# A change to a kernel

A Trainium2 kernel in raw Bass. Each change is traced through the code before it is run; then its result is given, and at the end why.

## The inputs

From the reference program:

~~~python
kernel_name = 'mk_seq_postln_d1_jaxref_r2_db3043'
_drawn_inputs = setup_inputs
def setup_inputs(seed: int=0):
    np.random.seed(seed)
    _w = jnp.asarray
    def _L0_attn_setup():
        import jax, jax.numpy as jnp
        import numpy as np
        import math
        D_MODEL = 512
        NHEAD = 16
        M = 128
        D_K = D_MODEL // NHEAD
        EPS = 1e-06
        def create_orf(key, d_k, m):
            k1, k2 = jax.random.split(key)
            n_blocks = math.ceil(m / d_k)
            blocks = jax.random.normal(k1, (n_blocks, d_k, d_k), dtype=jnp.float32)
            q, _ = jnp.linalg.qr(blocks)
            scale = jnp.linalg.norm(jax.random.normal(k2, (m, d_k), dtype=jnp.float32), axis=1)
            return scale[:, None] * q.reshape(-1, d_k)[:m]
        def feature_map(x, orf):
            m, d_k = orf.shape
            proj = x @ orf.T / d_k ** 0.25
            norm = jnp.sum(x * x, axis=-1, keepdims=True) / (2.0 * math.sqrt(d_k))
            return (jnp.exp(proj - norm) + EPS) / math.sqrt(m)
        key = jax.random.key(seed)
        ks = jax.random.split(key, 10)
        s = 1.0 / math.sqrt(D_MODEL)
        inp = {'x': jax.random.normal(ks[0], (4, 2048, D_MODEL), dtype=jnp.float32)}
        names = ['q', 'k', 'v', 'o']
        for i, n in enumerate(names):
            inp[f'W{n}'] = jax.random.uniform(ks[1 + 2 * i], (D_MODEL, D_MODEL), dtype=jnp.float32, minval=-s, maxval=s)
            inp[f'b{n}'] = jax.random.uniform(ks[2 + 2 * i], (D_MODEL,), dtype=jnp.float32, minval=-s, maxval=s)
        inp['orf'] = create_orf(ks[9], D_K, M)
        return inp
    _L0_attn_in = _L0_attn_setup()
    def _L0_ffn_setup():
        import jax, jax.numpy as jnp
        import numpy as np
        EPS = 1e-05
        @jax.custom_vjp
        def ste_quantize(w):
            scale = jnp.maximum(jnp.mean(jnp.abs(w)), EPS)
            return jnp.clip(jnp.round(w / scale), -1.0, 1.0)
        def _ste_fwd(w):
            return (ste_quantize(w), None)
        def _ste_bwd(_, g):
            return (g,)
        ste_quantize.defvjp(_ste_fwd, _ste_bwd)
        key = jax.random.key(seed)
        k1, k2 = jax.random.split(key)
        x = jax.random.normal(k1, (8, 4096, 512), dtype=jnp.float32)
        weight = jax.random.normal(k2, (512, 512), dtype=jnp.float32) * 0.02
        return {'x': x, 'weight': weight}
    _L0_ffn_in = _L0_ffn_setup()
    _d = {'L0_attn_x': _L0_attn_in['x'], 'L0_attn_Wq': _L0_attn_in['Wq'], 'L0_attn_bq': _L0_attn_in['bq'], 'L0_attn_Wk': _L0_attn_in['Wk'], 'L0_attn_bk': _L0_attn_in['bk'], 'L0_attn_Wv': _L0_attn_in['Wv'], 'L0_attn_bv': _L0_attn_in['bv'], 'L0_attn_Wo': _L0_attn_in['Wo'], 'L0_attn_bo': _L0_attn_in['bo'], 'L0_attn_orf': _L0_attn_in['orf'], 'L0_ffn_weight': _L0_ffn_in['weight']}
    _x0 = _d['L0_attn_x']
    _d['L0_attn_x'] = jax.random.normal(jax.random.fold_in(jax.random.key(seed), 1), (8, 1024, 512), dtype=_x0.dtype)
    del _x0
    return _d
def setup_inputs(seed=0):
    import zlib
    import numpy as np
    out = dict(_drawn_inputs(seed))
    spreads = {}
    factors = {}
    for name, (base, spread) in spreads.items():
        noise = np.random.default_rng([zlib.crc32(name.encode()), seed]).standard_normal(out[name].shape)
        drawn = base * np.exp(spread * noise) if base else spread * noise
        out[name] = jnp.asarray(drawn.astype(out[name].dtype))
    for name, factor in factors.items():
        out[name] = (out[name] * factor).astype(out[name].dtype)
    return out
~~~

## The kernel

This version passes the check below. Parts that the changes do not touch are left out, as marked.

~~~python
import math
from contextlib import ExitStack
import concourse.bass as bass
from concourse import mybir
F32, F32R = mybir.dt.float32, mybir.dt.float32r
ACT, ALU = mybir.ActivationFunctionType, mybir.AluOpType
B, L, D, H, DH, M = 8, 1024, 512, 16, 32, 128
P = 128
KT = D // P
TT = L // P
HG = 4
NG = H // HG
NU = 2 * NG
HALF = L // 2
EPS, LN_EPS, W_EPS = 1e-6, 1e-5, 1e-5
C_EXP = DH ** -0.25
A_SQ = math.sqrt(1.0 / (2.0 * math.sqrt(DH)) / C_EXP)
QK = 3 * DH + 2
WARM = 24
KK = 2 * DH + 4
def sums_on_pe(b, g):
    return b + 1 == B and g + 1 == NG
def is_key(u):
    return u % 2 == 0
def unit_stages(b, u):
    g = u // 2
    def later(k):
        n = NU * b + u + k
        return (n // NU, n % NU) if n < NU * B else None
    def project(unit, h, part):
        return [("P", *unit, h, part)] if unit else []
    def take(kind, unit, h):
        return [(kind, *unit, h)] if unit else []
    def f(*tiles):
        return [("F", b, u, n) for n in tiles]
    def xt(*tiles):
        return [("XT", b + 1, t) for t in tiles] if b + 1 < B else []
    two, three = later(2), later(3)
# ... lines 39 to 41 left out
    lift = [("LIFT", *two), ("NL", *two)] if two else []
    if is_key(u):
        st = [[("ST", b - 1, t)] if u == 0 and b else [] for t in (TT - 2, TT - 1)]
        half = [("G", b, g, r) for r in range(4)]
# ... lines 46 to 92 left out
def last_output_stages(b):
    def o(t, *chunks):
        return [("OK", b, t, k) for k in chunks or range(KT)]
    g = NG - 1
    seq = o(3) + [("R", b, g, 1, 0), ("AG", b, g, 1, 0), ("YT", b, 0), ("LN", b, 3), ("Y", b, 1)]
    seq += [("A", b, 5)] + o(4, 0, 1, 2) + [("YT", b, 1), ("FF", b, 0), ("R", b, g, 1, 1), ("AG", b, g, 1, 1), ("Y", b, 2)]
    seq += [("A", b, 6), ("A", b, 7)]
    for t in range(4, TT):
        seq += o(t, 3) + [("LN", b, t)] + (o(t + 1, 0, 1, 2) if t + 1 < TT else []) + [("YT", b, t - 2), ("ST", b, t - 4), ("Y", b, t - 1), ("FF", b, t - 3)]
    seq += [("YT", b, TT - 2), ("ST", b, TT - 4), ("Y", b, TT - 1), ("FF", b, TT - 3), ("YT", b, TT - 1), ("FF", b, TT - 2)]
    return seq + [("ST", b, TT - 3), ("FF", b, TT - 1), ("ST", b, TT - 2), ("ST", b, TT - 1)]
# ... lines 104 to 107 left out
    def v(t):
        return [("V", b + 1, t)]
# ... lines 110 to 120 left out
def projected(u, h):
    return [("P", 0, u, h, 0), ("P", 0, u, h, 1), ("S", 0, u, h), ("L", 0, u, h), ("Q", 0, u, h)]
def first(kind, *tiles):
    return [(kind, 0, t) for t in tiles]
PROLOGUE = [("W", 0, 0, 0), ("W", 0, 0, 1)] + first("XT", 0) + [("W", 0, 0, 2), ("W", 0, 0, 3)] + first("LW", 1)
# ... lines 126 to 131 left out
SCHEDULE = list(PROLOGUE)
# ... lines 133 to 136 left out
RING = {"V": (0, 1), "P": (0, 1), "O": (0, 1), "FF": (0, 1), "F": (2, 3, 4), "YT": (2, 3, 4)}
def ring(stage):
    if stage[0] == "OK":
        return (0, 1) if stage[2] < 2 else (0, 1, 2, 3, 4)
    if stage[0] in ("YT", "FF") and stage[1] + 1 == B:
        return (0, 1, 2, 3, 4)
    return RING.get(stage[0])
def bank_uses(seq):
    at = {stage: n for n, stage in enumerate(seq)}
    last = [(-1, None)] * 5
# ... lines 147 to 165 left out
def attention_kernel(nc, x, xt, wq, wk, wv, wo, wff, bias, bo, orf, out):
# ... lines 167 to 170 left out
    with ctx:
        def sb(name, shape, dt=F32):
            return ctx.enter_context(nc.sbuf_tensor(name, shape, dt))
        def sem(name):
            return ctx.enter_context(nc.semaphore(name))
        XH, XL = sb("x_hi", [P, KT, L], F32R), sb("x_lo", [P, KT, L], F32R)
        VA = sb("values_then_attention", [P, TT, D])
        ST = sb("stacks", [P, 2, 4 * L], F32R)
        WH = {w: sb(f"W{w}_hi", [P, KT, D], F32R) for w in "qkvo"}
        WL = {w: sb(f"W{w}_lo", [P, KT, D], F32R) for w in "qkvo"}
        WT3 = sb("W_ternary", [P, KT, D], F32R)
        EH, EL = sb("unit_hi", [P, 2, L], F32R), sb("unit_lo", [P, 2, L], F32R)
        SQ = sb("squares", [P, L])
        FE = sb("features", [P, 8, HG, M + 1])
        XR, X4 = sb("rows", [P, 4, D]), sb("fifth_x", [P, D])
        BO = sb("out_bias", [P, D])
        ident = sb("ident", [P, P])
        WQS = sb("orf_query", [P, HG, M], F32R)
        MA = sb("orf_key_a", [P, 2 * M], F32R)
        MB = sb("orf_key_b", [P, 2, 2 * M], F32R)
        ones = sb("ones", [P, P])
        KVS = sb("kv_ksum", [P, 2, 2 * P])
        KVT = sb("kv_ksum_t", [P, 2 * P])
        TQ, NT = sb("squares_turned", [P, HALF]), sb("norms_turned", [P, DH])
        NN = sb("norm_rows", [P, 2, 2, DH], F32R)
        DR = sb("den", [P, 2, HALF])
        DT = sb("dens_turned", [P, 16 * (DH + 2)])
        cols = sb("cols", [P, 128])
        def col(a, n=1):
            return cols[:, a:a + n]
        BC, ABC, BVC = col(0, NU), col(NU, NU), col(2 * NU, KT)
        EPSL, EXPO, EV = col(21), col(22), col(23)
        NSUM = col(96, DH)
        SC, HS, NHS = col(25), col(26), col(27)
        RSUM, CC, WSUM = col(28, 2 * NG), col(36, 2 * NG), col(44, KT)
        turned = DT[:, :].rearrange("p (a c) -> p a c", c=DH + 2)
        by_token = [col(64 + 16 * h, 16) for h in range(2)]
        stats = sb("stats", [P, 2, 4, 12])
        def ln(kind, t, a, n=1):
            return stats[:, kind, t % 4, a:a + n]
        PS = [ctx.enter_context(nc.psum_tensor(f"ps{i}", [P, 512], F32)) for i in range(8)]
        ND, DN = PS[5:7], PS[7]
        class Signal:
            def __init__(self, name, per, credit=0, step=1):
                self.sem, self.per, self.credit, self.step = sem(name), per, credit, step
            def nth(self, batch, k):
                return (self.credit + k + batch * self.per) * self.step
# ... lines 218 to 220 left out
        t_o, t_yt, t_ff = Signal("o_done", TT), Signal("yt_done", TT), Signal("ff_done", TT, 1)
        a_xhi, a_v, a_p = Signal("x_hi_ready", TT), Signal("v_ready", TT), Signal("unit_hi_sq_ready", 4 * NU)
        a_exp, a_kc = Signal("features_ready", 8 * NU), Signal("kv_copied", 3 * NG)
        a_c = Signal("eps_sums_ready", 2 * NG)
        a_ahi = Signal("a_hi_ready", TT)
        a_y, a_yhi, a_out = Signal("y_ready", TT), Signal("y_hi_ready", TT), Signal("out_ready", TT)
        v_xlo, v_plo, v_n = Signal("x_lo_ready", 4, 4), Signal("unit_lo_ready", 2 * NU), Signal("norms_ready", 3 * NU, 2)
        v_sq, v_ns = Signal("squares_read", 2 * NU, 2), Signal("squares_summed", 2 * NU, 2)
        v_ks = Signal("features_added", 7 * NG)
        v_kvc = Signal("kv_ready", NG)
        v_dt, v_dr = Signal("den_turned", 2 * NG, 1), Signal("den_steps", 2 * 2 * NG)
        v_rc, v_a = Signal("reciprocal_ready", 2 * NG, 0, 2), Signal("attention_ready", 2 * NG, 2, 2)
        v_alo, v_ylo = Signal("a_lo_ready", TT, TT), Signal("y_lo_ready", TT, 2)
        v_ln = [Signal("ln1_steps", 3 * TT, 1), Signal("ln2_steps", 3 * TT, 4)]
        g_xlo = Signal("x_lo_ready_pool", 4)
        g_xb = Signal("x_plus_bias_ready", TT)
        a_ghi, v_glo = Signal("group_hi_ready", 0), Signal("group_lo_ready", 0)
        groups = [stage[2:] for stage in SCHEDULE if stage[0] == "AG"]
        g_ln = [Signal("ln1_scale_ready", 3 * TT), Signal("ln2_scale_ready", 3 * TT)]
        d_xl = [Signal(f"x_loaded{t}", 1, 0, 16) for t in range(TT)]
        d_xr = [Signal(f"rows_loaded{t}", 1, 0, 16) for t in range(TT)]
        d_st = [Signal(f"rows_stored{s}", TT // 4, 1, 16) for s in range(4)]
        def x_split(b, t):
            if b == 0:
                return v_xlo.sem, t + 1
            return (v_xlo.sem, v_xlo.nth(b, t + 1)) if t < 4 else (g_xlo.sem, g_xlo.nth(b - 1, t - 3))
        KEY_LIFTS, QUERY_LIFTS = 10, 12
        lifted = [Signal("keys_lifted", NG * KEY_LIFTS, 1, 16), Signal("queries_lifted", NG * QUERY_LIFTS, 1, 16)]
        KEY_NORMS, QUERY_NORMS = 4, 2
        n_lifted = [Signal("norms_lifted_even", NG * KEY_NORMS, 0, 16), Signal("norms_lifted_odd", NG * QUERY_NORMS, 0, 16)]
        def unit_lifted(eng, b, u):
            sig, count = lifted[u % 2], (KEY_LIFTS if is_key(u) else QUERY_LIFTS) * (u // 2 + 1)
            eng.wait_ge(sig.sem, sig.nth(b, count))
        def norms_lifted(eng, b, u):
            sig = n_lifted[u % 2]
            if b or u >= 0:
                eng.wait_ge(sig.sem, sig.nth(b, (KEY_NORMS if is_key(u) else QUERY_NORMS) * (u // 2 + 1)))
        s_ld, s_k, s_act, s_pool = (sem(n) for n in ("setup_loaded", "setup_consts", "setup_w_hi", "setup_ones"))
        s_wlo, s_chain, s_cols, s_orf = (sem(n) for n in ("setup_w_lo", "setup_chain", "setup_columns", "setup_orf"))
        s_bvo, s_bo, s_abs, s_sum, s_scale, s_tern = (sem(n) for n in (
            "setup_bias_product", "setup_bias", "setup_w_abs", "setup_w_sum", "setup_w_scale", "setup_ternary"))
        s_pin, s_bld, s_ones = sem("carries_a_wait"), sem("setup_bo_loaded"), sem("setup_ones_written")
        s_wv = [sem(f"setup_wv{k}") for k in range(KT)]
        s_w = [sem(f"setup_w_{w}") for w in "kqof"]
        staged_a = FE[:, 0:4].rearrange("p a h m -> p (a h m)")[:, 0:KT * D].rearrange("p (k o) -> p k o", k=KT)
        raw = {"v": staged_a, "k": XR[:, :, :], "q": staged_a, "o": XR[:, :, :]}
        raw_ff = XR[:, :, :]
        orf_t = DR[:, 1, 0:P]
        bv_rep = DR[:, 0, :]
        rounded = WT3[:, 0, 0:M]
        masks = KVS[:, 0:2, :].rearrange("p a (b m) -> p (a b) m", m=M)
        def x_stage(b, t):
            flat = (X4[:, :] if t == 4 else XR[:, t % 5, :]) if b else VA[:, t, :]
            return flat.rearrange("p (k c) -> p k c", k=KT)
        def normed(b, t):
            return XR[:, t % 4, :] if b + 1 < B else VA[:, t, :]
        last_hi, last_lo = (X[:, :, :].rearrange("p k (s d) -> p (k s) d", d=D) for X in (XH, XL))
        def group_tokens(g, at):
            t0, n = (4 * at[0], 4) if len(at) == 1 else (4 * at[0] + 2 * at[1], 2)
            return slice(t0, t0 + n), slice(P * g, P * (g + 1))
        def turned_rows(b, t):
            if b + 1 < B:
                return ST[:, 1, 2048:2560], ST[:, 1, 2560:3072]
            return last_hi[:, t, :], last_lo[:, t, :]
        def x_rows(t):
            return XR[:, t, :].rearrange("p (a m) -> p a m", a=HG) if t < 4 else FE[:, t - 4, :, 0:M]
# ... lines 287 to 299 left out
        BANKING = bank_uses(SCHEDULE)
        def steps():
            for stage, (bank, old) in zip(SCHEDULE, BANKING):
                ps = None if bank is None else PS[bank]
                yield stage[0], stage[1], stage[2:], ps, old
        block = ctx.enter_context(nc.Block())
        @block.sync
        def _(sp):
            def by_chunk(w):
                return w.rearrange("p (k o) -> p k o", k=KT)
            def load_x(b, t):
                sp.dma_start(x_stage(b, t), xt_tiles[b, t]).then_inc(d_xl[t].sem, 16)
            for k in range(KT):
                sp.dma_start(raw["v"][:, k, :], by_chunk(wv)[:, k, :]).then_inc(s_wv[k], 16)
                if k == 0:
                    load_x(0, 0)
            for t in range(1, 4):
                load_x(0, t)
            sp.dma_start(raw["k"], by_chunk(wk)).then_inc(s_w[0], 16)
            for t in range(4, TT):
                load_x(0, t)
            sp.dma_start(BO[:, :], bo.unsqueeze(0).broadcast_to([P, D])).then_inc(s_bld, 16)
            for sig in lifted:
                sp.sem_inc(sig.sem, sig.credit * sig.step)
            def wait(semaphore, value):
                sp.wait_ge(semaphore, value)
                sp.sem_inc(s_pin, 1)
            def load_rows(b, t):
                sp.dma_start(x_rows(t), x_tiles[b, t].rearrange("p (a m) -> p a m", a=HG)).then_inc(d_xr[t].sem, 16)
            for kind, b, at, _, _ in steps():
                if kind == "LW":
# ... lines 331 to 336 left out
                    dst, src = ((raw["q"], wq), (raw["o"], wo), (raw_ff, wff))[n - 1]
                    sp.dma_start(dst, by_chunk(src)).then_inc(s_w[n], 16)
                elif kind == "LX":
                    t = at[0]
# ... lines 341 to 350 left out
                elif kind == "LR":
                    t = at[0]
                    if t >= 4:
                        wait(t_gg.sem, t_gg.nth(b, 2 * NG))
                    elif b + 1 < B:
                        wait(*x_split(b + 1, t + 5 if t < 3 else t))
# ... lines 357 to 359 left out
                elif kind == "LIFT":
                    u = at[0]
                    slot = ST[:, u % 2, :].bitcast(F32)
                    hi, lo, sig = EH[:, u % 2, :].bitcast(F32), EL[:, u % 2, :].bitcast(F32), lifted[u % 2]
                    wait(t_f.sem, t_f.nth(b, 8 * (u - 1)))
                    wait(a_p.sem, a_p.nth(b, 4 * u + 3))
                    if u == 1:
                        wait(v_plo.sem, v_plo.nth(b, 2 * u + 2))
                        for h in (3, 0, 1, 2):
                            if h == 0:
                                wait(t_o.sem, t_o.nth(b, 0))
                            elif h == 2:
                                wait(t_ff.sem, t_ff.nth(b, 0))
                            c = slice(L * h, L * (h + 1))
                            for r, src in ((0, hi), (2 * DH, hi), (DH, lo)):
                                sp.dma_start(slot[r:r + DH, c], src[DH * h:DH * (h + 1), :]).then_inc(sig.sem, 16)
                        continue
                    for h in range(HG):
                        src = hi[DH * h:DH * (h + 1), :]
                        if is_key(u):
                            r, c = 2 * DH * (h % 2), L * (h // 2)
                            sp.dma_start(slot[r:r + DH, c:c + L], src).then_inc(sig.sem, 16)
                        else:
                            sp.dma_start(slot[0:DH, L * h:L * (h + 1)], src).then_inc(sig.sem, 16)
                            sp.dma_start(slot[2 * DH:3 * DH, L * h:L * (h + 1)], src).then_inc(sig.sem, 16)
                    if is_key(u):
                        for p in range(2):
                            sp.dma_start(slot[0:2 * DH, L * (2 + p):L * (3 + p)],
                                         hi[2 * DH * p:2 * DH * (p + 1), :]).then_inc(sig.sem, 16)
                    wait(v_plo.sem, v_plo.nth(b, 2 * u + 2))
                    for h in range(HG):
                        r, c = (2 * DH * (h % 2) + DH, L * (h // 2)) if is_key(u) else (DH, L * h)
                        sp.dma_start(slot[r:r + DH, c:c + L], lo[DH * h:DH * (h + 1), :]).then_inc(sig.sem, 16)
        @block.gpsimd
        def _(pool):
            filled = [1]
            def fill_where(t, base, pattern, cm, fill):
                pool.wait_ge(s_k, filled[0])
                filled[0] += 1
                nc.gpsimd.affine_select(out=t, in_=t, compare_op=ALU.not_equal, fill=fill, base=base,
                                        pattern=pattern, channel_multiplier=cm).then_inc(s_k, 1)
            nc.gpsimd.memset(ones[:, :], 1.0).then_inc(s_ones, 1)
            nc.gpsimd.memset(ident[:, :], 0.0)
            nc.gpsimd.memset(KVS[:, 0:2, :], 0.0)
            nc.gpsimd.memset(EXPO, -0.5)
            nc.gpsimd.memset(EPSL, EPS * L)
            for t in (WQS, MA, MB):
                last = nc.gpsimd.memset(t[:].bitcast(F32), 0.0)
            last.then_inc(s_k, 1)
            fill_where(ident[:, :], 0, [[-1, P]], 1, 1.0)
            k_rows = masks[2 * DH:KK].rearrange("p (a b) m -> p a b m", a=2)
            fill_where(k_rows, 0, [[0, 2], [-1, 2], [0, M]], 1, -1.0)
            fill_where(k_rows, -2, [[0, 2], [-1, 2], [0, M]], 1, -1.0)
            nc.gpsimd.memset(masks[3 * DH:QK], -1.0).then_inc(s_k, 1)
            pool.wait_ge(s_wlo, 12)
            nc.gpsimd.memset(FE[:, :, :, M:M + 1], 1.0).then_inc(s_pool, 1)
            def layer_scale(k, b, t):
                sig, n = g_ln[k], 3 * t
                pool.wait_ge(v_ln[k].sem, v_ln[k].nth(b, 3 * t + 3))
                nc.gpsimd.tensor_scalar(ln(k, t, 8), ln(k, t, 7), LN_EPS, None, ALU.add).then_inc(sig.sem, 1)
                pool.wait_ge(sig.sem, sig.nth(b, n + 1))
                nc.gpsimd.tensor_tensor(ln(k, t, 10), ln(k, t, 8), EXPO, ALU.pow).then_inc(sig.sem, 1)
                pool.wait_ge(sig.sem, sig.nth(b, n + 2))
                nc.gpsimd.tensor_scalar(ln(k, t, 11), ln(k, t, 6), ln(k, t, 10), -1.0, ALU.mult, ALU.mult).then_inc(sig.sem, 1)
            def wait(semaphore, value):
                pool.wait_ge(semaphore, value)
                pool.sem_inc(s_pin, 1)
            def lift_norms(b, u):
                slot = ST[:, u % 2, :].bitcast(F32)
                wait(t_f.sem, t_f.nth(b, 8 * (u - 1)))
                if u == 1:
                    wait(t_ff.sem, t_ff.nth(b, 0))
                wait(v_n.sem, v_n.nth(b, 3 * u + 3))
                for part in range(2):
                    if is_key(u):
                        for p in range(2):
                            row, c = 2 * DH + 2 * part, L * (2 + p)
                            pool.dma_start(slot[row:row + 2, c:c + L].rearrange("o (t c) -> o t c", c=DH),
                                           NN[2 * DH * p:2 * DH * (p + 1), u % 2, part, :].bitcast(F32))\
                                .then_inc(n_lifted[0].sem, 16)
                    else:
                        row = 3 * DH + part
                        pool.dma_start(slot[row:row + 1, :].rearrange("o (t c) -> o t c", c=DH),
                                       NN[:, u % 2, part, :].bitcast(F32)).then_inc(n_lifted[1].sem, 16)
            for kind, b, at, _, _ in steps():
                t = at[0] if at else 0
                if kind == "NL":
                    lift_norms(b, t)
                elif kind == "XT" and b and t >= 4:
                    c = slice(P * t, P * (t + 1))
                    pool.wait_ge(a_xhi.sem, a_xhi.nth(b, t + 1))
                    nc.gpsimd.tensor_tensor(XL[:, :, c], x_stage(b, t), XH[:, :, c].bitcast(F32),
                                            ALU.subtract).then_inc(g_xlo.sem, 1)
                elif kind == "A":
                    pool.wait_ge(d_xr[t].sem, d_xr[t].nth(b, 1))
                    if b + 1 == B and t < 2:
                        pool.wait_ge(v_kvc.sem, v_kvc.nth(b, NG))
                    elif b + 1 == B and t < 4:
                        pool.wait_ge(v_glo.sem, v_glo.nth(0, groups.index((NG - 1, 0, 1)) + 1))
                    if b == 0 and t == 0:
                        pool.wait_ge(s_bo, 1)
                    nc.gpsimd.tensor_tensor(x_rows(t), x_rows(t), BO[:, :].rearrange("p (a m) -> p a m", a=HG), ALU.add).then_inc(g_xb.sem, 1)
                elif kind == "LN":
                    layer_scale(0, b, t)
# ... lines 464 to 466 left out
        def _(act):
# ... lines 468 to 472 left out
            def split_hi(b, t):
                act.wait_ge(v_a.sem, v_a.nth(b, 6 + t // 4) + t % 4 // 2 + 1)
                if t < 2:
                    act.wait_ge(t_f.sem, t_f.nth(b, 8 * NU))
                else:
                    act.wait_ge(t_o.sem, t_o.nth(b, t - 1))
                nc.scalar.activation(ST[:, 1, D * (t % 2):D * (t % 2 + 1)], VA[:, t, :], ACT.Copy).then_inc(a_ahi.sem, 1)
            def apply_norm(k, b, t):
                act.wait_ge(g_ln[k].sem, g_ln[k].nth(b, 3 * t + 3))
                row = normed(b, t)
                nc.scalar.activation(row, row, ACT.Identity, scale=ln(k, t, 10), bias=ln(k, t, 11))\
                    .then_inc((a_y, a_out)[k].sem, 1)
            for kind, b, at, ps, _ in steps():
# ... lines 486 to 502 left out
                elif kind == "V":
                    act.wait_ge(t_v.sem, t_v.nth(b, u + 1))
                    act.wait_ge(v_alo.sem, v_alo.nth(b, u + 1 - TT))
                    nc.scalar.activation(VA[:, u, :], ps[:, :], ACT.Copy).then_inc(a_v.sem, 1)
                elif kind == "S":
                    h, half = at[1], slice(HALF * at[1], HALF * (at[1] + 1))
# ... lines 509 to 511 left out
                    if h == 0:
                        unit_lifted(act, b, u - 2)
                    nc.scalar.activation(EH[:, u % 2, half], ps[:, :], ACT.Identity, bias=BC[:, u:u + 1]).then_inc(a_p.sem, 1)
                    act.wait_ge(v_sq.sem, v_sq.nth(b, 2 * (u - 1) + h + 1))
                    nc.scalar.activation(SQ[:, half], ps[:, :], ACT.Square, bias=ABC[:, u:u + 1],
# ... lines 517 to 563 left out
                elif kind == "YT":
                    act.wait_ge(t_yt.sem, t_yt.nth(b, u + 1))
                    nc.scalar.activation(turned_rows(b, u)[0], ps[:, :], ACT.Copy).then_inc(a_yhi.sem, 1)
                elif kind == "ST":
                    apply_norm(1, b, u)
                    act.wait_ge(a_out.sem, a_out.nth(b, u + 1))
                    act.dma_start(out_tiles[b, u], normed(b, u)).then_inc(d_st[u % 4].sem, 16)
            for sig in d_st:
                act.wait_ge(sig.sem, sig.nth(B, 0))
        @block.vector
        def _(dve):
            for sig in (v_a, v_alo, v_ylo, v_ln[0], v_ln[1], v_dt, v_sq, v_ns, v_n):
                dve.sem_inc(sig.sem, sig.credit * sig.step)
            chain = [0]
            def link(ins):
                chain[0] += 1
                ins.then_inc(s_chain, 1)
                dve.wait_ge(s_chain, chain[0])
            def constant_columns():
                dve.wait_ge(s_k, 5)
                dve.wait_ge(s_ld, 16 * 3)
                nc.vector.tensor_scalar(ABC, BC, A_SQ, None, ALU.mult)
                for k in range(KT):
                    last = nc.vector.tensor_scalar(bv_rep[:, P * k:P * (k + 1)], ones[:, :], BVC[:, k:k + 1], None, ALU.mult)
                last.then_inc(s_cols, 1)
            def constant_rows():
                wT = orf_t
                for r in range(2):
                    for h in range(HG):
                        nc.vector.tensor_copy(WQS[DH * r:DH * (r + 1), h, :], wT[DH * r:DH * (r + 1), 0:M])
                for r in range(4):
                    a = r // 2
                    nc.vector.tensor_copy(MA[DH * r:DH * (r + 1), M * a:M * (a + 1)], wT[DH * r:DH * (r + 1), 0:M])
                link(nc.vector.tensor_copy(rounded, wT[:, 0:M]))
                for h in range(HG):
                    r = slice(2 * DH, 3 * DH)
                    nc.vector.tensor_tensor(WQS[r, h, :], wT[r, 0:M], rounded[r, :].bitcast(F32), ALU.subtract)
                for p in range(2):
                    for a in range(2):
                        r = slice(DH * a, DH * (a + 1))
                        nc.vector.tensor_tensor(MB[r, p, M * a:M * (a + 1)], wT[r, 0:M], rounded[r, :].bitcast(F32), ALU.subtract)
                nc.vector.tensor_copy(WQS[3 * DH:QK, :, :], masks[3 * DH:QK])
                last = nc.vector.tensor_copy(MB[2 * DH:KK, :, :].rearrange("p a (b m) -> p (a b) m", b=2), masks[2 * DH:KK])
                last.then_inc(s_orf, 1)
            def weight_scale():
                dve.wait_ge(s_sum, 1)
                link(nc.vector.reduce_sum(SC, ND[1][:, 0:KT], axis=mybir.AxisListType.X))
                link(nc.vector.tensor_scalar(SC, SC, 1.0 / (D * D), W_EPS, ALU.mult, ALU.max))
                link(nc.vector.tensor_scalar(HS, SC, 0.5, None, ALU.mult))
                nc.vector.tensor_scalar(NHS, SC, -0.5, None, ALU.mult).then_inc(s_scale, 1)
            def ternary(k):
                dve.wait_ge(s_scale, 1)
                link(nc.vector.tensor_scalar(WT3[:, k, :], raw_ff[:, k, :], NHS, None, ALU.is_lt))
                nc.vector.scalar_tensor_tensor(out=WT3[:, k, :], in0=raw_ff[:, k, :], scalar=HS, in1=WT3[:, k, :].bitcast(F32),
                                               op0=ALU.is_gt, op1=ALU.subtract).then_inc(s_tern, 1)
            def layer_stats(k, b, t, source):
                sig, row, n = v_ln[k], normed(b, t), 3 * t
                source().then_inc(sig.sem, 1)
                dve.wait_ge(sig.sem, sig.nth(b, n + 1))
                nc.vector.bn_stats(ln(k, t, 0, 6), row).then_inc(sig.sem, 1)
                dve.wait_ge(sig.sem, sig.nth(b, n + 2))
                dve.sem_inc(s_pin, 1)
                nc.vector.bn_aggr(ln(k, t, 6, 2), ln(k, t, 0, 6)).then_inc(sig.sem, 1)
            def add_features(b, g, r):
                if r == 0:
                    return
                dve.wait_ge(a_exp.sem, a_exp.nth(b, 16 * g + r + 1))
                total = DR[:, 0, :].rearrange("p (a m) -> p a m", a=HG)
                if r == 1:
                    dve.wait_ge(v_a.sem, v_a.nth(b, max(2 * g - 1, 0)))
                    ins = nc.vector.tensor_tensor(total, FE[:, 0, :, 0:M], FE[:, 1, :, 0:M], ALU.add)
                else:
                    dve.wait_ge(v_ks.sem, v_ks.nth(b, 7 * g + r - 1))
                    ins = nc.vector.tensor_tensor(total, total, FE[:, r, :, 0:M], ALU.add)
                ins.then_inc(v_ks.sem, 1)
            def split_lo(b, t):
                dve.wait_ge(a_ahi.sem, a_ahi.nth(b, t + 1))
                nc.vector.tensor_tensor(ST[:, 1, 1024 + D * (t % 2):1024 + D * (t % 2 + 1)], VA[:, t, :],
                                        ST[:, 1, D * (t % 2):D * (t % 2 + 1)].bitcast(F32), ALU.subtract).then_inc(v_alo.sem, 1)
            for kind, b, at, ps, _ in steps():
                u = at[0] if at else 0
                if kind == "W":
                    for k in at[1:] or range(KT):
                        w = "vkqo"[u]
                        dve.wait_ge(s_act, 4 * u + k + 1)
                        nc.vector.tensor_tensor(WL[w][:, k, :], raw[w][:, k, :], WH[w][:, k, :].bitcast(F32),
                                                ALU.subtract).then_inc(s_wlo, 1)
                elif kind == "C":
                    (constant_columns, constant_rows)[u]()
# ... lines 653 to 660 left out
                elif kind == "XT" and (b == 0 or u < 4):
                    dve.wait_ge(a_xhi.sem, a_xhi.nth(b, u + 1))
                    c = slice(P * u, P * (u + 1))
                    nc.vector.tensor_tensor(XL[:, :, c], x_stage(b, u), XH[:, :, c].bitcast(F32),
                                            ALU.subtract).then_inc(v_xlo.sem, 1)
                elif kind == "L":
                    h, half = at[1], slice(HALF * at[1], HALF * (at[1] + 1))
# ... lines 668 to 670 left out
                    nc.vector.scalar_tensor_tensor(out=EL[:, u % 2, half], in0=ps[:, :], scalar=BC[:, u:u + 1],
                                                   in1=EH[:, u % 2, half].bitcast(F32), op0=ALU.add,
                                                   op1=ALU.subtract).then_inc(v_plo.sem, 1)
                elif kind == "Q":
                    h, half = at[1], slice(HALF * at[1], HALF * (at[1] + 1))
# ... lines 676 to 684 left out
                elif kind == "N":
# ... lines 686 to 690 left out
                    norms_lifted(dve, b, u - 2)
                    nc.vector.tensor_copy(NN[:, u % 2, 0, :], NT[:, :]).then_inc(v_n.sem, 1)
                    dve.wait_ge(v_n.sem, v_n.nth(b, n + 2))
                    nc.vector.tensor_tensor(NN[:, u % 2, 1, :], NT[:, :], NN[:, u % 2, 0, :].bitcast(F32), ALU.subtract).then_inc(v_n.sem, 1)
                elif kind == "KVT":
                    dve.wait_ge(t_kvt.sem, t_kvt.nth(b, u + 1))
# ... lines 697 to 727 left out
                elif kind == "AG":
                    tiles, c = group_tokens(u, at[1:])
                    dve.wait_ge(a_ghi.sem, a_ghi.nth(0, groups.index(at) + 1))
                    nc.vector.tensor_tensor(last_lo[:, tiles, c], VA[:, tiles, c], last_hi[:, tiles, c].bitcast(F32),
                                            ALU.subtract).then_inc(v_glo.sem, 1)
                elif kind == "LN":
                    dve.wait_ge(t_o.sem, t_o.nth(b, u + 1))
# ... lines 735 to 742 left out
                elif kind == "YT":
                    dve.wait_ge(a_yhi.sem, a_yhi.nth(b, u + 1))
                    hi, lo = turned_rows(b, u)
                    nc.vector.tensor_tensor(lo, ps[:, :], hi.bitcast(F32), ALU.subtract).then_inc(v_ylo.sem, 1)
                elif kind == "FF":
                    dve.wait_ge(t_ff.sem, t_ff.nth(b, u + 1))
# ... lines 749 to 754 left out
        def _(pe):
# ... lines 756 to 759 left out
            for _ in range(WARM):
                mm(DN[:, 0:P], ones[:, :], ones[:, :], start=True, stop=True)
            def products(out, terms):
                for n, (a, b) in enumerate(terms):
                    last = mm(out, a, b, start=(n == 0), stop=(n == len(terms) - 1))
                return last
            for kind, b, at, ps, old in steps():
# ... lines 767 to 776 left out
                elif kind == "WS":
                    pe.wait_ge(s_abs, KT)
                    mm(ND[1][:, 0:KT], ones[:, :], WSUM, start=True, stop=True).then_inc(s_sum, 1)
                elif kind == "V":
                    c = slice(P * u, P * (u + 1))
                    pe.wait_ge(*x_split(b, u))
                    for k in range(KT):
# ... lines 784 to 786 left out
                        mm(ps[:, :], XH[:, k, c], WL["v"][:, k, :], start=False, stop=False)
                        last = mm(ps[:, :], XL[:, k, c], WH["v"][:, k, :], start=False, stop=(k == KT - 1))
                    last.then_inc(t_v.sem, 1)
                elif kind == "P":
                    w, g, h, part = "kq"[u % 2], u // 2, at[1], at[2]
                    o, c = slice(P * g, P * (g + 1)), slice(HALF * h, HALF * (h + 1))
                    if u == 0 and part == 0:
                        pe.wait_ge(*x_split(b, 4 * h + 3))
                    if b == 0 and u < 2 and h == 0:
                        pe.wait_ge(s_wlo, 6 + 4 * u + 2 * part)
                    terms = [t for k in range(KT) for t in (
                        (WH[w][:, k, o], XH[:, k, c]), (WL[w][:, k, o], XH[:, k, c]), (WH[w][:, k, o], XL[:, k, c]))]
                    for n in range(6 * part, 6 * part + 6):
                        last = mm(ps[:, :], *terms[n], start=(n == 0), stop=(n == len(terms) - 1))
                    if part:
                        last.then_inc(t_p.sem, 1)
                elif kind == "F":
                    r = at[1]
                    if r == 0:
                        if b == 0 and u == 0:
                            pe.wait_ge(s_orf, 1)
                        unit_lifted(pe, b, u)
                        norms_lifted(pe, b, u)
                    slot = ST[:, u % 2, :]
                    if is_key(u):
                        for p in range(2):
                            at_a, at_b = L * p + P * r, L * (2 + p) + P * r
                            last = products(ps[:, 256 * p:256 * (p + 1)], [(slot[:, at_a:at_a + P], MA[:, :]),
                                                                          (slot[0:KK, at_b:at_b + P], MB[0:KK, p, :])])
                    else:
                        h, half = r % 4, r // 4
                        c = L * h + HALF * half
                        last = mm(ps[:, :], WQS[0:QK, h, :], slot[0:QK, c:c + HALF], start=True, stop=True)
                    last.then_inc(t_f.sem, 1)
                elif kind == "G":
                    r, kv = at[1], ND[0]
                    pe.wait_ge(a_exp.sem, a_exp.nth(b, 16 * u + r + 1))
                    if u == 0:
                        pe.wait_ge(a_v.sem, a_v.nth(b, r + 1))
                        if b == 0 and r == 0:
                            pe.wait_ge(s_pool, 1)
                    if r == 0:
                        pe.wait_ge(v_a.sem, v_a.nth(b, max(2 * u - 1, 0)))
                    for h in range(HG):
                        rows = slice(DH * h, DH * (h + 1))
                        last = mm(kv[rows, 0:M + 1], VA[:, r, P * u + DH * h:P * u + DH * (h + 1)], FE[:, r, h, :],
                                  start=(r == 0), stop=(r == 7), tile_position=(0, DH * h), skip_group_check=True)
                        if sums_on_pe(b, u):
                            last = mm(kv[rows, 2 * M:3 * M], ones[:, 0:DH], FE[:, r, h, 0:M], start=False, stop=(r == 7),
                                      tile_position=(0, DH * h), skip_group_check=True)
                    if r == 7 and not sums_on_pe(b, u):
                        pe.wait_ge(v_ks.sem, v_ks.nth(b, 7 * u + 7))
                        for h in range(HG):
                            rows = slice(DH * h, DH * (h + 1))
                            last = mm(kv[rows, 2 * M:3 * M], ones[:, 0:DH], DR[:, 0, M * h:M * (h + 1)],
                                      start=False, stop=True, tile_position=(0, DH * h), skip_group_check=True)
                    last.then_inc(t_g.sem, 1)
                elif kind == "KVT":
# ... lines 845 to 865 left out
                elif kind == "O":
# ... lines 867 to 871 left out
                    terms = [t for k in range(KT) for t in (
                        (ah[:, P * k:P * (k + 1)], WH["o"][:, k, :]), (ah[:, P * k:P * (k + 1)], WL["o"][:, k, :]),
                        (al[:, P * k:P * (k + 1)], WH["o"][:, k, :]))]
                    products(ps[:, :], terms).then_inc(t_o.sem, 1)
                elif kind == "OK":
                    k = at[1]
                    part = (k, u // 4) if k < NG - 1 else (k, u // 4, u % 4 // 2)
                    pe.wait_ge(v_glo.sem, v_glo.nth(0, groups.index(part) + 1))
                    a_hi, a_lo = (X[:, u, P * k:P * (k + 1)] for X in (last_hi, last_lo))
                    mm(ps[:, :], a_hi, WH["o"][:, k, :], start=(k == 0), stop=False)
# ... lines 882 to 890 left out
                elif kind == "FF":
# ... lines 892 to 895 left out
                    terms = [(part[:, P * k:P * (k + 1)], WT3[:, k, :]) for k in range(KT) for part in (hi, lo)]
                    products(ps[:, :], terms).then_inc(t_ff.sem, 1)
def kernel(**inputs):
    import numpy as _np
# ... lines 900 to 902 left out
    def given(name):
        return _np.ascontiguousarray(inputs["L0_" + name])
    def weight(name):
        return _np.ascontiguousarray(given(name).T.reshape(KT, P, D).transpose(1, 0, 2)).reshape(P, KT * D)
    def columns(name):
        return given(name).reshape(KT, P).T
# ... lines 909 to 912 left out
    laid_out = {"x": x, "x_t": xt, "Wq_t": weight("attn_Wq"), "Wk_t": weight("attn_Wk"), "Wv_t": weight("attn_Wv"),
                "Wo_t": weight("attn_Wo"), "ffn_t": weight("ffn_weight"), "bias_columns": bias, "bo": given("attn_bo"),
                "orf_t": _np.tile(given("attn_orf").T, (4, 1))}
    nc = _bacc.Bacc("TRN2", target_bir_lowering=False, num_devices=1, dynamic_dma_scratch_size=4096)
    arrays, args = {}, []
    for name, a in laid_out.items():
        a = _np.ascontiguousarray(a)
        arrays["in_" + name] = a
        args.append(nc.dram_tensor("in_" + name, a.shape, _mybir.dt.from_np(a.dtype), kind="ExternalInput").ap())
    args.append(nc.dram_tensor("out_0", (B, L, D), _mybir.dt.float32, kind="ExternalOutput").ap())
# ... lines 923 to 926 left out
~~~

## The check

Each version is built for the chip and then run in the instruction-level simulator with its race detector on. The run must end, and the outputs must be finite and agree with the reference within bounds. A version can fail by a data race, a semaphore race, a deadlock, NaN or inf, wrong values, a read of memory that it has not written, or a refusal by the build. The simulator fills memory that was never written with NaN and refuses most reads of bytes that still belong to an earlier tile.

## Change 1, to the kernel above

~~~diff
--- before.py
+++ after.py
@@ -17,7 +17,6 @@
 A_SQ = math.sqrt(1.0 / (2.0 * math.sqrt(DH)) / C_EXP)
 QK = 3 * DH + 2
 WARM = 24
-KK = 2 * DH + 4
 def sums_on_pe(b, g):
     return b + 1 == B and g + 1 == NG
 def is_key(u):
@@ -185,9 +184,7 @@
         XR, X4 = sb("rows", [P, 4, D]), sb("fifth_x", [P, D])
         BO = sb("out_bias", [P, D])
         ident = sb("ident", [P, P])
-        WQS = sb("orf_query", [P, HG, M], F32R)
-        MA = sb("orf_key_a", [P, 2 * M], F32R)
-        MB = sb("orf_key_b", [P, 2, 2 * M], F32R)
+        ORF = sb("orf_stack", [P, HG, M], F32R)
         ones = sb("ones", [P, P])
         KVS = sb("kv_ksum", [P, 2, 2 * P])
         KVT = sb("kv_ksum_t", [P, 2 * P])
@@ -244,17 +241,16 @@
             if b == 0:
                 return v_xlo.sem, t + 1
             return (v_xlo.sem, v_xlo.nth(b, t + 1)) if t < 4 else (g_xlo.sem, g_xlo.nth(b - 1, t - 3))
-        KEY_LIFTS, QUERY_LIFTS = 10, 12
-        lifted = [Signal("keys_lifted", NG * KEY_LIFTS, 1, 16), Signal("queries_lifted", NG * QUERY_LIFTS, 1, 16)]
-        KEY_NORMS, QUERY_NORMS = 4, 2
-        n_lifted = [Signal("norms_lifted_even", NG * KEY_NORMS, 0, 16), Signal("norms_lifted_odd", NG * QUERY_NORMS, 0, 16)]
+        LIFTS, NORMS = 3 * HG, 2
+        lifted = [Signal("keys_lifted", NG * LIFTS, 1, 16), Signal("queries_lifted", NG * LIFTS, 1, 16)]
+        n_lifted = [Signal("norms_lifted_even", NG * NORMS, 0, 16), Signal("norms_lifted_odd", NG * NORMS, 0, 16)]
         def unit_lifted(eng, b, u):
-            sig, count = lifted[u % 2], (KEY_LIFTS if is_key(u) else QUERY_LIFTS) * (u // 2 + 1)
-            eng.wait_ge(sig.sem, sig.nth(b, count))
+            sig = lifted[u % 2]
+            eng.wait_ge(sig.sem, sig.nth(b, LIFTS * (u // 2 + 1)))
         def norms_lifted(eng, b, u):
             sig = n_lifted[u % 2]
             if b or u >= 0:
-                eng.wait_ge(sig.sem, sig.nth(b, (KEY_NORMS if is_key(u) else QUERY_NORMS) * (u // 2 + 1)))
+                eng.wait_ge(sig.sem, sig.nth(b, NORMS * (u // 2 + 1)))
         s_ld, s_k, s_act, s_pool = (sem(n) for n in ("setup_loaded", "setup_consts", "setup_w_hi", "setup_ones"))
         s_wlo, s_chain, s_cols, s_orf = (sem(n) for n in ("setup_w_lo", "setup_chain", "setup_columns", "setup_orf"))
         s_bvo, s_bo, s_abs, s_sum, s_scale, s_tern = (sem(n) for n in (
@@ -376,20 +372,11 @@
                         continue
                     for h in range(HG):
                         src = hi[DH * h:DH * (h + 1), :]
-                        if is_key(u):
-                            r, c = 2 * DH * (h % 2), L * (h // 2)
-                            sp.dma_start(slot[r:r + DH, c:c + L], src).then_inc(sig.sem, 16)
-                        else:
-                            sp.dma_start(slot[0:DH, L * h:L * (h + 1)], src).then_inc(sig.sem, 16)
-                            sp.dma_start(slot[2 * DH:3 * DH, L * h:L * (h + 1)], src).then_inc(sig.sem, 16)
-                    if is_key(u):
-                        for p in range(2):
-                            sp.dma_start(slot[0:2 * DH, L * (2 + p):L * (3 + p)],
-                                         hi[2 * DH * p:2 * DH * (p + 1), :]).then_inc(sig.sem, 16)
+                        for r in (0, 2 * DH):
+                            sp.dma_start(slot[r:r + DH, L * h:L * (h + 1)], src).then_inc(sig.sem, 16)
                     wait(v_plo.sem, v_plo.nth(b, 2 * u + 2))
                     for h in range(HG):
-                        r, c = (2 * DH * (h % 2) + DH, L * (h // 2)) if is_key(u) else (DH, L * h)
-                        sp.dma_start(slot[r:r + DH, c:c + L], lo[DH * h:DH * (h + 1), :]).then_inc(sig.sem, 16)
+                        sp.dma_start(slot[DH:2 * DH, L * h:L * (h + 1)], lo[DH * h:DH * (h + 1), :]).then_inc(sig.sem, 16)
         @block.gpsimd
         def _(pool):
             filled = [1]
@@ -403,13 +390,9 @@
             nc.gpsimd.memset(KVS[:, 0:2, :], 0.0)
             nc.gpsimd.memset(EXPO, -0.5)
             nc.gpsimd.memset(EPSL, EPS * L)
-            for t in (WQS, MA, MB):
-                last = nc.gpsimd.memset(t[:].bitcast(F32), 0.0)
-            last.then_inc(s_k, 1)
+            nc.gpsimd.memset(ORF[:].bitcast(F32), 0.0).then_inc(s_k, 1)
             fill_where(ident[:, :], 0, [[-1, P]], 1, 1.0)
-            k_rows = masks[2 * DH:KK].rearrange("p (a b) m -> p a b m", a=2)
-            fill_where(k_rows, 0, [[0, 2], [-1, 2], [0, M]], 1, -1.0)
-            fill_where(k_rows, -2, [[0, 2], [-1, 2], [0, M]], 1, -1.0)
+            pool.wait_ge(s_k, 2)
             nc.gpsimd.memset(masks[3 * DH:QK], -1.0).then_inc(s_k, 1)
             pool.wait_ge(s_wlo, 12)
             nc.gpsimd.memset(FE[:, :, :, M:M + 1], 1.0).then_inc(s_pool, 1)
@@ -431,16 +414,9 @@
                     wait(t_ff.sem, t_ff.nth(b, 0))
                 wait(v_n.sem, v_n.nth(b, 3 * u + 3))
                 for part in range(2):
-                    if is_key(u):
-                        for p in range(2):
-                            row, c = 2 * DH + 2 * part, L * (2 + p)
-                            pool.dma_start(slot[row:row + 2, c:c + L].rearrange("o (t c) -> o t c", c=DH),
-                                           NN[2 * DH * p:2 * DH * (p + 1), u % 2, part, :].bitcast(F32))\
-                                .then_inc(n_lifted[0].sem, 16)
-                    else:
-                        row = 3 * DH + part
-                        pool.dma_start(slot[row:row + 1, :].rearrange("o (t c) -> o t c", c=DH),
-                                       NN[:, u % 2, part, :].bitcast(F32)).then_inc(n_lifted[1].sem, 16)
+                    row = 3 * DH + part
+                    pool.dma_start(slot[row:row + 1, :].rearrange("o (t c) -> o t c", c=DH),
+                                   NN[:, u % 2, part, :].bitcast(F32)).then_inc(n_lifted[u % 2].sem, 16)
             for kind, b, at, _, _ in steps():
                 t = at[0] if at else 0
                 if kind == "NL":
@@ -580,7 +556,7 @@
                 ins.then_inc(s_chain, 1)
                 dve.wait_ge(s_chain, chain[0])
             def constant_columns():
-                dve.wait_ge(s_k, 5)
+                dve.wait_ge(s_k, 3)
                 dve.wait_ge(s_ld, 16 * 3)
                 nc.vector.tensor_scalar(ABC, BC, A_SQ, None, ALU.mult)
                 for k in range(KT):
@@ -590,21 +566,12 @@
                 wT = orf_t
                 for r in range(2):
                     for h in range(HG):
-                        nc.vector.tensor_copy(WQS[DH * r:DH * (r + 1), h, :], wT[DH * r:DH * (r + 1), 0:M])
-                for r in range(4):
-                    a = r // 2
-                    nc.vector.tensor_copy(MA[DH * r:DH * (r + 1), M * a:M * (a + 1)], wT[DH * r:DH * (r + 1), 0:M])
+                        nc.vector.tensor_copy(ORF[DH * r:DH * (r + 1), h, :], wT[DH * r:DH * (r + 1), 0:M])
                 link(nc.vector.tensor_copy(rounded, wT[:, 0:M]))
                 for h in range(HG):
                     r = slice(2 * DH, 3 * DH)
-                    nc.vector.tensor_tensor(WQS[r, h, :], wT[r, 0:M], rounded[r, :].bitcast(F32), ALU.subtract)
-                for p in range(2):
-                    for a in range(2):
-                        r = slice(DH * a, DH * (a + 1))
-                        nc.vector.tensor_tensor(MB[r, p, M * a:M * (a + 1)], wT[r, 0:M], rounded[r, :].bitcast(F32), ALU.subtract)
-                nc.vector.tensor_copy(WQS[3 * DH:QK, :, :], masks[3 * DH:QK])
-                last = nc.vector.tensor_copy(MB[2 * DH:KK, :, :].rearrange("p a (b m) -> p (a b) m", b=2), masks[2 * DH:KK])
-                last.then_inc(s_orf, 1)
+                    nc.vector.tensor_tensor(ORF[r, h, :], wT[r, 0:M], rounded[r, :].bitcast(F32), ALU.subtract)
+                nc.vector.tensor_copy(ORF[3 * DH:QK, :, :], masks[3 * DH:QK]).then_inc(s_orf, 1)
             def weight_scale():
                 dve.wait_ge(s_sum, 1)
                 link(nc.vector.reduce_sum(SC, ND[1][:, 0:KT], axis=mybir.AxisListType.X))
@@ -809,14 +776,13 @@
                         norms_lifted(pe, b, u)
                     slot = ST[:, u % 2, :]
                     if is_key(u):
-                        for p in range(2):
-                            at_a, at_b = L * p + P * r, L * (2 + p) + P * r
-                            last = products(ps[:, 256 * p:256 * (p + 1)], [(slot[:, at_a:at_a + P], MA[:, :]),
-                                                                          (slot[0:KK, at_b:at_b + P], MB[0:KK, p, :])])
+                        for h in range(HG):
+                            last = mm(ps[:, M * h:M * (h + 1)], slot[0:QK, L * h + P * r:L * h + P * (r + 1)],
+                                      ORF[0:QK, h, :], start=True, stop=True)
                     else:
                         h, half = r % 4, r // 4
                         c = L * h + HALF * half
-                        last = mm(ps[:, :], WQS[0:QK, h, :], slot[0:QK, c:c + HALF], start=True, stop=True)
+                        last = mm(ps[:, :], ORF[0:QK, h, :], slot[0:QK, c:c + HALF], start=True, stop=True)
                     last.then_inc(t_f.sem, 1)
                 elif kind == "G":
                     r, kv = at[1], ND[0]
~~~

### Trace

1. Hunks in diff order.
- `KK` is removed.
- `WQS`, `MA`, `MB` become one buffer, `ORF` [128, 4, 128] F32R.
- `KEY_LIFTS`/`QUERY_LIFTS` become `LIFTS = 12`, and `KEY_NORMS`/`QUERY_NORMS` become `NORMS = 2`. This touches the `lifted` and `n_lifted` semaphores.
- SP `LIFT`: even units use the query layout in `ST[:, 0, :]`.
- Pool setup: one memset of `ORF`, two `fill_where` calls gone, an explicit `s_k` wait of 2 added.
- Pool `lift_norms`: one path, rows 96 and 97.
- DVE: `s_k` threshold 5 to 3, and `constant_rows` builds only `ORF`.
- PE `F`: key units issue four K=98 matmuls of 128 columns into a ring bank.

2. Does the `s_k` count still reach every printed wait? The increments are the `ORF` memset (1), `fill_where(ident...)` (2) and the masks memset (3). `fill_where` waits for `filled[0]`=1, which the first memset meets. `pool.wait_ge(s_k, 2)` is met by the ident fill. DVE waits for 3. Each value has exactly one producer, and the Pool issues them in a chain. No circle and no ambiguous increment appears. Waits on `s_k` inside omitted lines cannot be checked.

3. Removed fills: did they also order the masks memset after the zeroing of `KVS`? `masks[3 * DH:QK]` is rows 96 to 97 of `KVS[:, 0:2, :]`, which `memset(KVS[:, 0:2, :], 0.0)` also writes. The Trainium skill says program order does not order the Pool's cores against each other, so the case has to be examined. The same partitions belong to the same core, which starts its share of a later instruction only after the earlier one. Besides, the added wait for 2 lies behind the ident fill, itself behind the `ORF` memset that follows the `KVS` memset in the queue. The waits removed with the fills are replaced by this one, so -1.0 is what remains in rows 96 and 97.

4. `ORF` bytes by name. Rows 0 to 31 and 32 to 63: `tensor_copy(ORF[DH * r:DH * (r + 1), h, :], wT...)` for r = 0, 1 and h = 0 to 3. Rows 64 to 95: `wT[r, 0:M] - rounded[r, :]`, with `rounded` linked through `s_chain` before the read. Rows 96 to 97: the masks, shape [2, 4, 128] on both sides, since `masks` views 2 x 256 as 4 x 128. All of rows 0 to 97 exist. Could the Pool zero land later than the copies? `constant_columns` waits `s_k` 3, and the zeroing is increment 1. The schedule's order of `C` 0 and `C` 1 is in partly omitted lines; nothing in the diff alters it.

5. `s_orf` now rides on the `ORF[3 * DH:QK]` copy, the last DVE instruction of the function. The earlier `ORF` writes carry no increment, so does its completion cover them? The Trainium skill describes VectorE's queue as strict FIFO and has the next operation start after the pipe empties, so the last completion follows the earlier writes. PE waits `s_orf` 1 at the first `F`, b=0, u=0, r=0. Later units follow in PE order.

6. Operands in DVE: the inputs of each subtraction, `wT[64:96]` and `rounded[64:96]`, both start in quadrant 2. The last copy starts at 96 on both sides. No cross-quadrant pair of inputs appears.

7. Lift count for a key unit. The hi loop issues 4 heads x 2 rows = 8 DMAs, the lo loop 4: 12 = `LIFTS`. For u=0, b=0, `nth(0, 12)` is (1+12)*16 = 208; the semaphore goes from its credit of 16 up by 192 to 208. For u=6 the count is 48: 49*16 = 784. Batch 1, u=0: (1+12+48)*16 = 976 = 784+192. Batch 7, u=6: (1+48+336)*16 = 6160. The odd branch u=1 still makes 4 x 3 = 12. For u-2 = -2, `-2 // 2 + 1` = 0, so `nth(b, 0)` names the previous batch's end.

8. Norm count. The key path issues two DMAs, one per `part`, on `n_lifted[u % 2]`. `nth(0, 2)` is 32 for u=0; u=6 gives 128; batch 1, u=0 gives 160. These match 16 per DMA. Can a later unit's DMA fill a wait for an earlier one? Unit u+2 first waits `t_f` at 8*(u+1), meaning unit u's matmuls, which had already waited for the whole of unit u's count. Lifts have that same gate, so the shared semaphore never has two units outstanding.

9. Slot layout, as a question: is the norms' order the same for keys? The old key path sent `NN[64p : 64p+64]` to two rows of 32 x 32, so partition 32h+t holds tokens 32t to 32t+31 of head h. The new DMA views one row of 4096 as [1, 128, 32], so partition 32h+t lands at column 1024h+32t. The hi pieces land at `L * h` too. For h=3, t=31 the last run is columns 4064 to 4095, the end of the slot. The destination is contiguous within one partition and no later dimension steps partitions.

10. Hazard on the slot: the new layout writes rows 68 to 97 of columns 2048 to 4095, not touched by keys before. Printed other users (`turned_rows`, `split_hi`, `split_lo`) index `ST[:, 1, ...]`; keys use `ST[:, 0, ...]`. Earlier readers of slot 0 are unit u-2's `F`, gated by `t_f.nth(b, 8 * (u - 1))`, which for u=0 is the previous batch's unit 6. Both the SP and the Pool path hold that wait. Hi sources are ready at `a_p` 4u+3, the second half's `EH` write; lo at `v_plo` 2u+2. The slot's 98 rows are fully written before `F`: 96 by lifts, 2 by norms, both waited for at r=0.

11. Matmul for key r=0, 3, 7. Stationary is `slot[0:98, L*h + 128r : +128]`, columns 1024h to 1024h+127 at r=0, 1024h+384 on at r=3, ending at 1024h+1023 for r=7. Moving is `ORF[0:98, h, :]`, 128 columns; output [128, 128] at columns 128h, total 512 fp32, one bank. Contraction lengths agree at 98. Values: hi·w + lo·w + hi·(w−rounded) − norm hi − norm lo, per head. The old MA/MB pair contributed exactly those terms, with heads 2p+a at column 256p+128a = 128h. Consumers see the same order.

12. Four `start=True` matmuls share a bank: does h=1 destroy h=0's output? The Trainium skill states that the first-matmul flag clears bits over the bank and leaves data untouched, and no later accumulating matmul touches those columns. Each group opens and closes in one instruction. The semaphore `t_f` is on h=3, and matmuls complete in order, so all four are in PSUM at the increment. The ring bank and its release are partly omitted (`bank_uses`, the `old` waits), unchanged by the hunks.

13. Space falls: `MA` (1 KiB) and `MB` (2 KiB) go, while `ORF` has the size of `WQS`. The names `MA`, `MB`, `WQS`, `KK`, `KEY_LIFTS` have no printed use left. The new moving width of 128 for F32R is half the old key width; the Trainium skill gives no lower limit on it, and `F` remains fp32 in PSUM.

14. Weighing: nothing found reaches a failure. The riskiest new access is PE reading `slot[0:QK, ...]` for keys, with rows 96 and 97 moved; `norms_lifted(pe, b, u)` with two DMAs per unit closes it, and the added `pool.wait_ge(s_k, 2)` keeps the mask rows ordered. Remaining doubt lies in omitted uses of the removed names or of `s_k`. The forecast is a pass.

Verdict before the run: it passes the check (chance of passing: 90 in 100).

### Result

The version passed the check. It also gave the right result on a Trainium2 chip.

## Why change 1 passed

A near version failed with a data race:

~~~text
RaceCondition: Serialization hazard (Pool instruction with Q7 core 6 writing SBUF partitions 96-111 then Pool instruction with Q7 core 0 writing SBUF partitions 96-111): the earlier instruction is Pool instruction #12 and engine Pool is only synchronized with Pool instructions through #10 when the current instruction issues; two Q7 cores both reading, or both writing, the same 16 SBUF partitions at the same time can corrupt data and hang the Pool engine (seen on trn2 hardware). Make the Pool engine wait for the earlier instruction's completion before it issues the current one.
Earlier instruction:
[cut]
~~~

From that version to this one:

~~~diff
--- before.py
+++ after.py
@@ -393,4 +393,5 @@
             nc.gpsimd.memset(ORF[:].bitcast(F32), 0.0).then_inc(s_k, 1)
             fill_where(ident[:, :], 0, [[-1, P]], 1, 1.0)
+            pool.wait_ge(s_k, 2)
             nc.gpsimd.memset(masks[3 * DH:QK], -1.0).then_inc(s_k, 1)
             pool.wait_ge(s_wlo, 12)
~~~

The easiest place to break is the Pool setup. The change drops the two `k_rows` fills, whose `pool.wait_ge(s_k, filled[0])` calls also held the Pool back. In the passing kernel those calls waited for 2 and then 3, so the `ident` fill was complete before `nc.gpsimd.memset(masks[3 * DH:QK], -1.0)` issued.

The rule comes from the message: two Q7 cores both writing the same 16 partitions need a completion wait between their instructions. Cores count from the operand's start partition. `ident[:, :]` starts at 0, so core 6 writes 96-111. The masks memset starts at 96, so core 0 handles 96-111. Different bytes do not help.

The near version had only the fill's own wait for 1, met by the `ORF` memset. The message names core 6 then core 0 on 96-111, with the Pool synchronized through #10 and the earlier instruction #12. The printed part does not name the operands; #12 is the `ident` fill, the only Pool write in the kernel's text between the `ORF` memset, already waited for, and the masks memset. `pool.wait_ge(s_k, 2)` waits for that fill, and so lies between the pair.

The rest holds: a key unit makes 12 lifts and 2 norm DMAs, and rows 0 to 97 of `ORF` are written before `s_orf`. This version also gave the right result on a chip.

The trace in hindsight. The forecast was right. Step 3 decided it, by the added wait for 2 "behind the ident fill", but only partly. Its words "The same partitions belong to the same core" are false: the `KVS` memset starts at 0 and uses core 6 on 96-111, while the masks memset starts at 96 and uses core 0. It also tested only the `KVS` bytes and never the `ident` fill, the earlier write of the pair in the message.

The recounts hold: 208, 784, 976 and 6160 for lifts; 32, 128 and 160 for norms. The pass settles for the check the doubts about left-out uses of `s_k` and removed names. Steps 4 and 12 left schedule order and bank release to partly omitted lines. Step 5 gave too strong a ground: the page it cites also says that the pipe flush is no data-visibility fence and that a next operation that is not held starts earlier. The kernel before the change likewise signalled `s_orf` on the last copy alone.

To carry over. When removing Pool instructions that carried waits, check each remaining pair of neighbouring Pool writes for two cores, counted from each operand's start partition, on the same 16 partitions, even where the buffers differ, and find the completion wait between them.
